# A change to a kernel

A Trainium2 kernel in Tile for eight cores. Each change is traced through the code before it is run; then its result is given, and at the end why.

## The inputs

From the reference program:

~~~python
kernel_name = 'mk_prb_d2_jaxref_r4_36f51a'
~~~

The reference program's inputs, by name, type and shape, before any split over the cores:

~~~text
L0_attn_x: bfloat16 [1, 2048, 512]
L0_attn_wq: bfloat16 [512, 512]
L0_attn_wk: bfloat16 [512, 128]
L0_attn_wv: bfloat16 [512, 128]
L0_attn_wo: bfloat16 [512, 512]
L0_ffn_W_up: bfloat16 [2048, 512]
L0_ffn_W_gate: bfloat16 [2048, 512]
L0_ffn_W_down: bfloat16 [512, 2048]
L1_attn_Wq: bfloat16 [512, 512]
L1_attn_bq: bfloat16 [512]
L1_attn_Wk: bfloat16 [512, 512]
L1_attn_bk: bfloat16 [512]
L1_attn_Wv: bfloat16 [512, 512]
L1_attn_bv: bfloat16 [512]
L1_attn_Wg: bfloat16 [512, 512]
L1_attn_bg: bfloat16 [512]
L1_ffn_Wa: bfloat16 [512, 1536]
L1_ffn_Wp: bfloat16 [512, 512]
L1_ffn_w_std: bfloat16 [16]
L1_ffn_w_rec: bfloat16 [16]
~~~

## The kernel

This version passes the check below.

~~~python
import math
import ml_dtypes
import numpy as np
import concourse.bass as bass
from concourse import mybir
from concourse.kernels.custom_comms.mesh import (
    tile_mesh_allgather_device,
    tile_mesh_alltoall_device,
    tile_mesh_reducescatter_device,
)
F32 = mybir.dt.float32
BF = mybir.dt.bfloat16
FH = mybir.dt.float16
ALU = mybir.AluOpType
ACT = mybir.ActivationFunctionType
AX = mybir.AxisListType
CORES = ("core_a", "core_b", "hbm")
GROUPS = [list(range(8))]
EPS = 1e-5
def input_shard_spec():
    return {
        "L0_attn_wq": (None, CORES),
        "L0_attn_wk": (None, CORES),
        "L0_attn_wv": (None, CORES),
        "L0_ffn_W_up": (CORES, None),
        "L0_ffn_W_gate": (CORES, None),
        "L0_ffn_W_down": (None, CORES),
        "L1_attn_Wq": (CORES, None),
        "L1_attn_Wk": (CORES, None),
        "L1_attn_Wv": (CORES, None),
        "L1_attn_Wg": (CORES, None),
        "L1_attn_bq": (CORES,),
        "L1_attn_bk": (CORES,),
        "L1_attn_bv": (CORES,),
        "L1_attn_bg": (CORES,),
        "L1_ffn_w_std": (CORES,),
        "L1_ffn_w_rec": (CORES,),
    }
def bc(ap, axis, n):
    a = ap.unsqueeze(axis)
    shape = list(a.shape)
    shape[axis] = n
    return a.to_broadcast(shape)
def kernel(tc, ins, outs):
    nc = tc.nc
    out = outs[0]
    x = ins["L0_attn_x"]
    V, S, P, T = nc.vector, nc.scalar, nc.gpsimd, nc.tensor
    eye = np.eye(128, dtype=np.float32)
    idx = np.arange(128)
    upper = (idx[:, None] <= idx[None, :]).astype(np.float32)
    freq = 10000.0 ** (-(np.arange(8, dtype=np.float32) * (2.0 / 16)))
    phase = np.arange(2048, dtype=np.float32)[:, None] * freq[None, :]
    low = np.concatenate([np.arange(64), np.arange(64)])
    mS, mT = np.where(upper.T > 0, 0.0, -1e30), np.where(upper > 0, 0.0, -1e30)
    c_bf = nc.inline_tensor(
        np.concatenate([eye[low], eye[low + 64], mS[low], mS[low + 64], mT[low], mT[low + 64], mS, mT,
                        np.ones((128, 128)), (idx[:, None] == 0) * np.ones((128, 128))], 1).astype(ml_dtypes.bfloat16), name="c_bf")
    c_id = nc.inline_tensor(eye.astype(ml_dtypes.bfloat16), name="c_id")
    c_fh = nc.inline_tensor(eye.astype(np.float16), name="c_fh")
    rope_t = np.stack([np.cos(phase), np.sin(phase)], 1).astype(np.float32)
    rope_t = rope_t.reshape(16, 128, 16).transpose(1, 0, 2).reshape(128, 256)
    c_f32 = nc.inline_tensor(
        np.ascontiguousarray(np.concatenate([upper, np.ones((128, 128)), eye, rope_t], 1).astype(np.float32)), name="c_f32")
    from contextlib import ExitStack
    with ExitStack() as es:
        pool = lambda name, bufs: es.enter_context(tc.tile_pool(name=name, bufs=bufs))
        cp = pool("const", 1)
        p1 = pool("work1", 1)
        p2 = pool("work2", 2)
        p4 = pool("work4", 4)
        pt_pool = pool("pt", 8)
        pst = es.enter_context(tc.psum_pool(name="pst", bufs=2))
        pmm = es.enter_context(tc.psum_pool(name="pmm", bufs=3))
        ppv = es.enter_context(tc.psum_pool(name="ppv", bufs=1))
        def mm():
            return pmm.tile([128, 512], F32, name="mm")
        def mmh(dt):
            return pmm.tile([128, 4, 128], dt, name="mm")
        cid = cp.tile([128, 128], BF, name="cid")
        cfh = cp.tile([128, 128], FH, name="cfh")
        cbf = cp.tile([128, 1280], BF, name="cbf")
        cf = cp.tile([128, 640], F32, name="cf")
        wqkv = cp.tile([128, 4, 96], BF, name="wqkv")
        S.dma_start(out=cid[:], in_=c_id[:, :])
        S.dma_start(out=wqkv[:, :, 0:64], in_=ins["L0_attn_wq"].rearrange("(k p) n -> p k n", p=128))
        S.dma_start(out=wqkv[:, :, 64:80], in_=ins["L0_attn_wk"].rearrange("(k p) n -> p k n", p=128))
        S.dma_start(out=wqkv[:, :, 80:96], in_=ins["L0_attn_wv"].rearrange("(k p) n -> p k n", p=128))
        xs = []
        for ch in range(4):
            t = p2.tile([128, 4, 512], BF, name="xs")
            xr = x[0, ch * 512:(ch + 1) * 512, :].rearrange("(t p) d -> p t d", p=128)
            if ch == 0:
                for h in range(2):
                    nc.sync.dma_start(out=t[:, 2 * h:2 * h + 2], in_=xr[:, 2 * h:2 * h + 2])
                S.dma_start(out=cf[:], in_=c_f32[:, :])
                S.dma_start(out=cfh[:], in_=c_fh[:, :])
                nc.sync.dma_start(out=cbf[:], in_=c_bf[:, :])
            else:
                nc.sync.dma_start(out=t[:], in_=xr)
            xs.append(t)
        idb = cid[:]
        h_e0, h_e1, h_s0, h_s1, h_t0, h_t1, maskS, maskST, onesb, e0 = (cbf[:, i * 128:(i + 1) * 128] for i in range(10))
        idh = cfh[:]
        tri, ones32, id32 = (cf[:, i * 128:(i + 1) * 128] for i in range(3))
        ropet = cf[:, 384:640].rearrange("p (t c f) -> p t c f", t=16, c=2)
        wraw = p1.tile([128, 3584], BF, name="pr1")
        wup = wraw[:, 0:1024].rearrange("p (a b) -> p a b", a=2)
        wgt = wraw[:, 1024:2048].rearrange("p (a b) -> p a b", a=2)
        wdn = wraw[:, 2048:3072].rearrange("p (a b) -> p a b", a=4)
        P.dma_start(out=wup, in_=ins["L0_ffn_W_up"].rearrange("(e p) d -> p e d", p=128))
        P.dma_start(out=wgt, in_=ins["L0_ffn_W_gate"].rearrange("(e p) d -> p e d", p=128))
        P.dma_start(out=wdn, in_=ins["L0_ffn_W_down"].rearrange("(k p) e -> p k e", p=128))
        pid = nc.sync.partition_id()
        pid4 = nc.sync.snap(pid % 4)
        xo = []
        for pc, off in enumerate((pid * 128, pid4 * 128 + 1024, pid4 * 128 + 1536)):
            t = cp.tile([128, 512], BF, name=f"xo{pc}")
            nc.sync.dma_start(out=t[:], in_=x[0, bass.ds(off, 128), :])
            xo.append(t)
        wo = cp.tile([128, 4, 512], BF, name="wo")
        nc.sync.dma_start(out=wo[:], in_=ins["L0_attn_wo"].rearrange("(k p) n -> p k n", p=128))
        wp = cp.tile([128, 4, 512], BF, name="wp")
        nc.sync.dma_start(out=wp[:], in_=ins["L1_ffn_Wp"].rearrange("(k p) n -> p k n", p=128))
        wl = [cp.tile([128, 512], BF, name=f"wl{i}") for i in range(2)]
        for i, nm in enumerate("qkvg"):
            nc.sync.dma_start(out=wl[i // 2][64 * (i % 2):64 * (i % 2) + 64, :], in_=ins["L1_attn_W" + nm][:, :])
        brow = cp.tile([128, 256], BF, name="brow")
        P.memset(brow[:], 0.0)
        for i, nm in enumerate("qkvg"):
            nc.sync.dma_start(out=brow[0:1, 64 * i:64 * i + 64], in_=ins["L1_attn_b" + nm][:].unsqueeze(0))
        wa = ins["L1_ffn_Wa"].rearrange("(k p) n -> p k n", p=128)
        was = cp.tile([128, 4, 192], BF, name="was")
        for o, w, base in ((0, 48, 0), (48, 48, 384), (96, 64, 768), (160, 16, 1280), (176, 16, 1408)):
            nc.sync.dma_start(out=was[:, :, o:o + w], in_=wa[:, :, bass.ds(pid * w + base, w)])
        wsr = cp.tile([128, 2, 2], BF, name="wsr")
        nc.sync.dma_start(out=wsr[:, 0, :], in_=ins["L1_ffn_w_std"][:].partition_broadcast(128))
        nc.sync.dma_start(out=wsr[:, 1, :], in_=ins["L1_ffn_w_rec"][:].partition_broadcast(128))
        zer = cp.tile([128, 512], FH, name="zer")
        P.memset(zer[:], 0.0)
        mhalf = cp.tile([128, 4], F32, name="mhalf")
        V.memset(mhalf[:], -0.5)
        half = cp.tile([128, 4], F32, name="half")
        V.memset(half[:], 0.5)
        cs_ps = mm()
        for k in range(4):
            T.matmul(cs_ps[:, 0:96], lhsT=onesb, rhs=wqkv[:, k, :], start=k == 0, stop=k == 3)
        csum = cp.tile([128, 96], F32, name="csum")
        V.tensor_copy(csum[:], cs_ps[:, 0:96])
        qT0 = [cp.tile([128, 2, 512], BF, name=f"qT_{c}") for c in range(4)]
        qT1 = [None] * 4
        kT0 = [cp.tile([128, 512], BF, name=f"kT0_{c}") for c in range(4)]
        v0 = [cp.tile([128, 4, 17], FH, name=f"v0_{c}") for c in range(4)]
        kT1 = [cp.tile([128, 2, 512], BF, name=f"kT1_{c}") for c in range(4)]
        v1 = [cp.tile([128, 4, 2, 33], FH, name=f"v1_{c}") for c in range(4)]
        xnT = {}
        qa0 = [cp.tile([128, 4, 4, 64], BF, name=f"qa0_{c}") for c in range(2)] * 2
        ka0 = [cp.tile([128, 4, 2, 64], BF, name=f"ka0_{c}") for c in range(2)] * 2
        qa1 = [cp.tile([128, 4, 2, 128], BF, name=f"qa1_{c}") for c in range(2)] * 2
        ka1 = [cp.tile([128, 4, 2, 128], BF, name=f"ka1_{c}") for c in range(2)] * 2
        for c in range(2):
            P.memset(qa0[c][:], 0.0)
            P.memset(ka0[c][:], 0.0)
            P.memset(ka0[c][:, :, :, 48:49], 1.0)
        for c in range(4):
            P.memset(v0[c][:, :, 16:17], 1.0)
        for c in range(2):
            P.memset(qa1[c][:], 0.0)
            P.memset(ka1[c][:], 0.0)
            P.memset(ka1[c][:, :, :, 96:97], 1.0)
        for c in range(4):
            P.memset(v1[c][:, :, :, 32:33], 1.0)
        def ln_stats(src, n):
            st = p2.tile([128, 4, 6], F32, name="bnst")
            mv = p2.tile([128, 4, 2], F32, name="bnmv")
            for t in range(n):
                V.bn_stats(out=st[:, t, :], in_=src[t])
                V.bn_aggr(out=mv[:, t, :], in_=st[:, t, :])
            ve = p2.tile([128, 4], F32, name="ve")
            V.tensor_scalar(ve[:, :n], mv[:, :n, 1], EPS, None, ALU.add)
            rs = p4.tile([128, 4], F32, name="rs")
            P.tensor_tensor(rs[:, :n], ve[:, :n], mhalf[:, :n], ALU.pow)
            nm = p4.tile([128, 4], F32, name="nm")
            V.tensor_scalar(nm[:, :n], mv[:, :n, 0], -1.0, None, ALU.mult)
            return rs, nm
        I32 = mybir.dt.int32
        kmax = {}
        def shift0(ch, rot, qa):
            sq = p1.tile([128, 4, 5, 16], F32, name="sq0")
            V.tensor_tensor(sq[:], rot[:].rearrange("p t (h d) -> p t h d", h=5), rot[:].rearrange("p t (h d) -> p t h d", h=5), ALU.mult)
            ns = p1.tile([128, 4, 5], F32, name="ns0")
            V.tensor_reduce(ns[:], sq[:], AX.X, ALU.add)
            km = p1.tile([128, 1], F32, name="km0")
            V.reduce_max(km[:], ns[:, :, 4], axis=AX.X)
            ps = mm()
            T.transpose(ps[0:1, 0:128], km[:], id32)
            kx = cp.tile([1, 1], F32, name=f"kx{ch}")
            V.reduce_max(kx[:], ps[0:1, 0:128], axis=AX.X)
            if ch:
                V.tensor_tensor(kx[:], kx[:], kmax[ch - 1][:], ALU.max)
            kmax[ch] = kx
            ps = mm()
            T.matmul(ps[:, 0:1], lhsT=ones32[0:1, :], rhs=kx[:], start=True, stop=True)
            kb = p1.tile([128, 1], F32, name="kb0")
            V.tensor_copy(kb[:], ps[:, 0:1])
            b2 = p1.tile([128, 4, 4], F32, name="b20")
            V.tensor_scalar(b2[:], ns[:, :, 0:4], kb[:, 0:1], None, ALU.mult)
            bi = p1.tile([128, 4, 4], I32, name="bi0")
            V.tensor_single_scalar(bi[:], b2[:].bitcast(I32), 1, ALU.logical_shift_right)
            bj = p1.tile([128, 4, 4], I32, name="bj0")
            V.tensor_scalar(bj[:], bi[:], float(0x1FBB4F2E), None, ALU.add)
            bb = bj[:].bitcast(F32)
            c1 = p1.tile([128, 4, 4], F32, name="c10")
            V.tensor_scalar(c1[:], bb, -1.04, 80.0, ALU.mult, ALU.add)
            V.scalar_tensor_tensor(qa[:, :, :, 48], bb, -0.4, c1[:], ALU.mult, ALU.min)
        def front0(ch):
            rs, nm = ln_stats([xs[ch][:, t, :] for t in range(4)], 4)
            xT = p1.tile([128, 4, 512], BF, name="xT")
            xnT[ch] = p2.tile([128, 4, 512], FH, name="xnT")
            for t in range(4):
                ps = mmh(BF)
                for k in range(4):
                    T.transpose(ps[:, k, :], xs[ch][:, t, k * 128:(k + 1) * 128], idb)
                nc.any.tensor_copy(xT[:, :, t * 128:(t + 1) * 128], ps[:])
            ps = mm()
            for t in range(4):
                for k in range(4):
                    T.matmul(ps[:, t * 96:(t + 1) * 96], lhsT=xT[:, k, t * 128:(t + 1) * 128], rhs=wqkv[:, k, :], start=k == 0, stop=k == 3)
            qkv = p1.tile([128, 4, 96], F32, name="qkv")
            for t in range(4):
                V.scalar_tensor_tensor(qkv[:, t, :], csum[:], nm[:, t:t + 1], ps[:, t * 96:(t + 1) * 96], ALU.mult, ALU.add)
            V.tensor_tensor(qkv[:], qkv[:], bc(rs[:], 2, 96), ALU.mult)
            cosr = bc(ropet[:, ch * 4:ch * 4 + 4, 0, :], 2, 5)
            sinr = bc(ropet[:, ch * 4:ch * 4 + 4, 1, :], 2, 5)
            qk = qkv[:, :, 0:80].rearrange("p t (h f c) -> p t h f c", h=5, c=2)
            a, b = qk[:, :, :, :, 0], qk[:, :, :, :, 1]
            rot = p1.tile([128, 4, 80], F32, name="rot")
            rv = rot[:].rearrange("p t (h f c) -> p t h f c", h=5, c=2)
            tm = p1.tile([128, 4, 4, 40], F32, name="ropetmp")
            tv = [tm[:, i].rearrange("p t (h f) -> p t h f", h=5) for i in range(4)]
            V.tensor_tensor(tv[0], a, cosr, ALU.mult)
            V.tensor_tensor(tv[1], b, sinr, ALU.mult)
            V.tensor_tensor(rv[:, :, :, :, 0], tv[0], tv[1], ALU.subtract)
            V.tensor_tensor(tv[2], a, sinr, ALU.mult)
            V.tensor_tensor(tv[3], b, cosr, ALU.mult)
            V.tensor_tensor(rv[:, :, :, :, 1], tv[2], tv[3], ALU.add)
            V.tensor_scalar(rot[:, :, 0:64], rot[:, :, 0:64], 0.25, None, ALU.mult)
            qa, ka = qa0[ch], ka0[ch]
            q4 = rot[:, :, 0:64].rearrange("p t (h d) -> p t h d", h=4)
            k4 = rot[:, :, 64:80]
            V.tensor_copy(qa[:, :, :, 0:16], q4)
            P.tensor_copy(qa[:, :, :, 32:48], qa[:, :, :, 0:16])
            V.tensor_tensor(qa[:, :, :, 16:32], q4, qa[:, :, :, 0:16], ALU.subtract)
            V.tensor_copy(ka[:, :, 0, 0:16], k4)
            V.tensor_tensor(ka[:, :, 0, 32:48], k4, ka[:, :, 0, 0:16], ALU.subtract)
            P.tensor_copy(ka[:, :, 0, 16:32], ka[:, :, 0, 0:16])
            P.tensor_copy(ka[:, :, 1, 0:48], ka[:, :, 0, 0:48])
            P.tensor_copy(v0[ch][:, :, 0:16], qkv[:, :, 80:96])
            shift0(ch, rot, qa)
            for pr in range(2):
                ps = mmh(BF)
                for t in range(4):
                    T.transpose(ps[:, t, :], qa[:, t, 2 * pr:2 * pr + 2, :].rearrange("p h c -> p (h c)"), idb)
                nc.any.tensor_copy(qT0[ch][:, pr, :], ps[:].rearrange("p t r -> p (t r)"))
            ps = mmh(BF)
            for t in range(4):
                T.transpose(ps[:, t, :], ka[:, t].rearrange("p h c -> p (h c)"), idb)
            nc.any.tensor_copy(kT0[ch][:], ps[:].rearrange("p t r -> p (t r)"))
            for t in range(4):
                xn = p2.tile([128, 512], FH, name="xn")
                V.tensor_scalar(xn[:], xs[ch][:, t, :], nm[:, t:t + 1], rs[:, t:t + 1], ALU.add, ALU.mult)
                ps = mmh(FH)
                for k in range(4):
                    T.transpose(ps[:, k, :], xn[:, k * 128:(k + 1) * 128], idh)
                nc.any.tensor_copy(xnT[ch][:, :, t * 128:(t + 1) * 128], ps[:])
        def attn(layer, b, slab, dst, exact=True):
            if layer == 0:
                heads, qT, kT, vv, qa, vw = 2, qT0, kT0, v0, qa0, 17
            else:
                heads, qT, kT, vv, qa, vw = 1, qT1, kT1, v1, qa1, 33
            rows = 128 // heads
            mcol = 48 if layer == 0 else 96
            nk = 4 * b + 4
            def kT_ap(r, c):
                return kT[c][r * rows:(r + 1) * rows, :] if layer == 0 else kT[c][:, slab, :]
            if not exact:
                qm = qT[b][:, slab, :]
            else:
                for ti in range(4):
                    for r in range(heads):
                        mp = p4.tile([128, 5], F32, name="mp")
                        n = 0
                        for c in range(b + 1):
                            w = 512 if c < b else 128 * (ti + 1)
                            ps = mm()
                            T.matmul(ps[:, :w], lhsT=qT[b][r * rows:(r + 1) * rows, slab, ti * 128:(ti + 1) * 128], rhs=kT_ap(r, c)[:, :w],
                                     start=True, stop=c < b)
                            if c == b and layer == 1:
                                T.matmul(ps[:, w - 128:w], lhsT=idb, rhs=maskS, start=False, stop=True)
                            if c == b and layer == 0:
                                rr = slice(r * 64, r * 64 + 64)
                                T.matmul(ps[:, w - 128:w], lhsT=h_e0[rr, :], rhs=h_s0[rr, :], start=False, stop=False)
                                T.matmul(ps[:, w - 128:w], lhsT=h_e1[rr, :], rhs=h_s1[rr, :], start=False, stop=True)
                            V.reduce_max(mp[:, n:n + 1], ps[:, :w], axis=AX.X)
                            n += 1
                        qs = qa[b][:, ti, 2 * slab + r, :] if layer == 0 else qa[b][:, ti, slab, :]
                        V.tensor_reduce(qs[:, mcol:mcol + 1], mp[:, :n], AX.X, ALU.max, negate=True)
                ps = mmh(BF)
                for t in range(4):
                    src = qa[b][:, t, 2 * slab:2 * slab + 2, :].rearrange("p h c -> p (h c)") if layer == 0 else qa[b][:, t, slab, :]
                    T.transpose(ps[:, t, :], src, idb)
                qmt = p2.tile([128, 512], BF, name="qm")
                V.tensor_copy(qmt[:], ps[:].rearrange("p t r -> p (t r)"))
                qm = qmt[:]
            pv = ppv.tile([128, 4, heads, vw], F32, name="pv")
            T.matmul(pv[:].rearrange("p t h c -> p (t h c)"), lhsT=zer[:, 0:128], rhs=zer[:, 0:4 * heads * vw], start=True, stop=False, skip_group_check=True)
            def pv_add(j, r, p_):
                va = vv[j // 4][:, j % 4, :] if layer == 0 else vv[j // 4][:, j % 4, slab, :]
                for ti in range(max(0, j - 4 * b), 4):
                    T.matmul(pv[:, ti, r, :], lhsT=p_[:, ti * 128:(ti + 1) * 128], rhs=va, start=False,
                             stop=j == 4 * b + ti, skip_group_check=True)
            if layer == 0:
                for j in range(nk):
                    d = j - 4 * b
                    c0 = 128 * d if d > 0 else 0
                    st = pst.tile([128, 2, 512], F32, name="st")
                    for r in range(2):
                        T.matmul(st[:, r, c0:], lhsT=kT_ap(r, j // 4)[:, (j % 4) * 128:(j % 4) * 128 + 128], rhs=qm[r * 64:(r + 1) * 64, c0:], start=True, stop=d < 0)
                    if d >= 0:
                        for r in range(2):
                            rr = slice(r * 64, r * 64 + 64)
                            T.matmul(st[:, r, c0:c0 + 128], lhsT=h_e0[rr, :], rhs=h_t0[rr, :], start=False, stop=False)
                            T.matmul(st[:, r, c0:c0 + 128], lhsT=h_e1[rr, :], rhs=h_t1[rr, :], start=False, stop=True)
                    p_ = pt_pool.tile([128, 2, 512], FH if exact else BF, name="pt")
                    S.activation(p_[:, :, c0:], st[:, :, c0:], ACT.Exp)
                    for r in range(2):
                        pv_add(j, r, p_[:, r, :])
            else:
                for j0 in range(0, nk, 2):
                    st = pst.tile([128, 2, 512], F32, name="st")
                    p_ = pt_pool.tile([128, 2, 512], FH, name="pt")
                    for jj in range(2):
                        j = j0 + jj
                        d = j - 4 * b
                        c0 = 128 * d if d > 0 else 0
                        T.matmul(st[:, jj, c0:], lhsT=kT_ap(0, j // 4)[:, (j % 4) * 128:(j % 4) * 128 + 128], rhs=qm[:, c0:], start=True, stop=d < 0)
                        if d >= 0:
                            T.matmul(st[:, jj, c0:c0 + 128], lhsT=idb, rhs=maskST, start=False, stop=True)
                            S.activation(p_[:, jj, c0:], st[:, jj, c0:], ACT.Exp)
                    if j0 < 4 * b:
                        S.activation(p_[:], st[:], ACT.Exp)
                    for jj in range(2):
                        pv_add(j0 + jj, 0, p_[:, jj, :])
            rec = p2.tile([128, 4, heads, 1], F32, name=f"rec{layer}")
            V.reciprocal(rec[:], pv[:, :, :, vw - 1:vw])
            V.tensor_tensor(dst, pv[:, :, :, 0:vw - 1], rec[:].to_broadcast([128, 4, heads, vw - 1]), ALU.mult)
        ffn = {}
        PIECE = (0, 0, 1, 2)
        def slot(ch):
            return (0, 4, 0, 4)[ch]
        def ffn_prep():
            sums = cp.tile([128, 4], F32, name="fsum")
            V.memset(sums[:], 0.0)
            for i, w in enumerate((wup, wgt, wdn)):
                V.tensor_reduce(sums[:, i:i + 1], w, AX.XY, ALU.add, apply_absolute_value=True)
            allsums = cp.tile([128, 8, 4], F32, name="fsums")
            tile_mesh_allgather_device(tc, allsums[:], sums[:], "R p f -> S p R f", replica_groups=GROUPS, stream="s")
            ps = mm()
            T.matmul(ps[:, 0:32], lhsT=ones32, rhs=allsums[:].rearrange("p r f -> p (r f)"), start=True, stop=True)
            sc = cp.tile([128, 4], F32, name="fsc")
            V.tensor_reduce(sc[:], ps[:, 0:32].rearrange("p (r f) -> p f r", r=8), AX.X, ALU.add)
            V.tensor_scalar(sc[:], sc[:], 1.0 / (2048 * 512), 1e-8, ALU.mult, ALU.add)
            th = cp.tile([128, 2, 4], F32, name="fth")
            V.tensor_scalar(th[:, 0, :], sc[:], 0.5, None, ALU.mult)
            V.tensor_scalar(th[:, 1, :], sc[:], -0.5, None, ALU.mult)
            osc = cp.tile([128, 1], F32, name="osc")
            V.tensor_tensor(osc[:], sc[:, 0:1], sc[:, 1:2], ALU.mult)
            V.tensor_tensor(osc[:], osc[:], sc[:, 2:3], ALU.mult)
            V.tensor_scalar(osc[:], osc[:], 0.5, None, ALU.mult)
            ffn["osc"] = osc
            ffn["hup"] = th[:, 0, 0:1]
            for i, (w, nm) in enumerate(((wup, "u"), (wgt, "g"), (wdn, "d"))):
                neg = p2.tile([128, 1024], BF, name="tmp2k")
                q = p2.tile([128, 1024], BF, name="tmp2k")
                wf = wraw[:, i * 1024:(i + 1) * 1024]
                V.tensor_scalar(neg[:], wf, th[:, 1, i:i + 1], None, ALU.is_lt)
                V.scalar_tensor_tensor(q[:], wf, th[:, 0, i:i + 1], neg[:], ALU.is_gt, ALU.subtract)
                if nm != "d":
                    wT = cp.tile([128, 4, 256], BF, name="wT" + nm)
                    for e in range(2):
                        ps = mmh(BF)
                        for k in range(4):
                            T.transpose(ps[:, k, :], q[:, e * 512 + k * 128:e * 512 + (k + 1) * 128], idb)
                        nc.any.tensor_copy(wT[:, :, e * 128:(e + 1) * 128], ps[:])
                else:
                    wT = cp.tile([128, 2, 512], BF, name="wT" + nm)
                    for e in range(2):
                        ps = mmh(BF)
                        for k in range(4):
                            T.transpose(ps[:, k, :], q[:, k * 256 + e * 128:k * 256 + (e + 1) * 128], idb)
                        nc.any.tensor_copy(wT[:, e, :], ps[:].rearrange("p k d -> p (k d)"))
                ffn[nm] = wT
        def ffn_chunk(ch, part):
            hid = p2.tile([128, 2, 512], BF, name="hid")
            for e in range(2):
                up = mm()
                for k in range(4):
                    T.matmul(up[:], lhsT=ffn["u"][:, k, e * 128:(e + 1) * 128], rhs=xnT[ch][:, k, :], start=k == 0, stop=k == 3)
                th = p1.tile([128, 512], F32, name="fth")
                S.activation(th[:], up[:], ACT.Tanh, scale=ffn["hup"])
                sl = p1.tile([128, 512], F32, name="fsl")
                V.scalar_tensor_tensor(sl[:], th[:], 1.0, up[:], ALU.add, ALU.mult)
                gt = mm()
                for k in range(4):
                    T.matmul(gt[:], lhsT=ffn["g"][:, k, e * 128:(e + 1) * 128], rhs=xnT[ch][:, k, :], start=k == 0, stop=k == 3)
                V.tensor_tensor(hid[:, e, :], sl[:], gt[:], ALU.mult)
            for t in range(4):
                dn = mm()
                for e in range(2):
                    T.matmul(dn[:], lhsT=hid[:, e, t * 128:(t + 1) * 128], rhs=ffn["d"][:, e, :], start=e == 0, stop=e == 1)
                V.tensor_scalar(part[:, slot(ch) + t, :], dn[:], ffn["osc"][:, 0:1], None, ALU.mult)
        w1 = cp.tile([128, 4, 448], BF, name="w1")
        cs1 = cp.tile([128, 4, 32], F32, name="cs1")
        def prep1():
            for i in range(2):
                ps = mmh(BF)
                for k in range(4):
                    T.transpose(ps[:, k, :], wl[i][:, k * 128:(k + 1) * 128], idb)
                nc.any.tensor_copy(w1[:, :, i * 128:(i + 1) * 128], ps[:])
            ra = cp.tile([128, 2, 2], F32, name="ra")
            P.tensor_scalar(ra[:, 0, :], wsr[:, 1, :], 0.1, None, ALU.is_gt)
            P.tensor_scalar(ra[:, 1, :], ra[:, 0, :], -1.0, 1.0, ALU.mult, ALU.add)
            sq = cp.tile([128, 2, 2], F32, name="sq1")
            P.tensor_scalar(sq[:], wsr[:], 1e-8, None, ALU.max)
            P.tensor_tensor(sq[:].rearrange("p a b -> p (a b)"), sq[:].rearrange("p a b -> p (a b)"), half[:], ALU.pow)
            for h in range(2):
                ql = was[:, :, 160 + 8 * h:168 + 8 * h]
                kl = was[:, :, 176 + 8 * h:184 + 8 * h]
                P.tensor_copy(w1[:, :, 256 + 32 * h:280 + 32 * h], was[:, :, 24 * h:24 * h + 24])
                P.tensor_copy(w1[:, :, 320 + 32 * h:344 + 32 * h], was[:, :, 48 + 24 * h:72 + 24 * h])
                t = p1.tile([128, 4, 4, 8], F32, name="seltmp")
                P.tensor_scalar(t[:, 0], kl, ra[:, 0, h:h + 1], None, ALU.mult)
                P.tensor_scalar(t[:, 1], ql, ra[:, 1, h:h + 1], None, ALU.mult)
                P.tensor_scalar(t[:, 2], ql, ra[:, 0, h:h + 1], None, ALU.mult)
                P.tensor_scalar(t[:, 3], kl, ra[:, 1, h:h + 1], None, ALU.mult)
                P.tensor_tensor(w1[:, :, 280 + 32 * h:288 + 32 * h], t[:, 0], t[:, 1], ALU.add)
                P.tensor_tensor(w1[:, :, 344 + 32 * h:352 + 32 * h], t[:, 2], t[:, 3], ALU.add)
                isq = 1.0 / math.sqrt(32.0)
                for (o, a, w) in ((0, 0, 24), (24, 1, 8)):
                    src = sq[:, a, h:h + 1].to_broadcast([128, w])
                    P.tensor_copy(cs1[:, 2 + h, o:o + w], src)
                    P.tensor_scalar(cs1[:, h, o:o + w], src, isq, None, ALU.mult)
            P.tensor_copy(w1[:, :, 384:448], was[:, :, 96:160])
        x1 = {}
        def mid(pc, o_rcv, ffn_sum):
            ps = mmh(FH)
            of = o_rcv[:].rearrange("p r c -> p (r c)")
            for k in range(4):
                T.transpose(ps[:, k, :], of[:, k * 128:(k + 1) * 128], idh)
            oT = p1.tile([128, 4, 128], FH, name="oT")
            V.tensor_copy(oT[:], ps[:])
            acc = mm()
            for k in range(4):
                T.matmul(acc[:], lhsT=oT[:, k, :], rhs=wo[:, k, :], start=k == 0, stop=k == 3)
            base = p2.tile([128, 512], F32, name="tmp2k")
            P.tensor_tensor(base[:], xo[pc][:], ffn_sum[:], ALU.add)
            x1[pc] = cp.tile([128, 512], F32, name=f"x1_{pc}")
            V.tensor_tensor(x1[pc][:], base[:], acc[:], ALU.add)
            rs, nm = ln_stats([x1[pc][:]], 1)
            xn = p2.tile([128, 512], FH, name="xn")
            V.tensor_scalar(xn[:], x1[pc][:], nm[:, 0:1], rs[:, 0:1], ALU.add, ALU.mult)
            ps = mmh(FH)
            for k in range(4):
                T.transpose(ps[:, k, :], xn[:, k * 128:(k + 1) * 128], idh)
            mine = p1.tile([128, 512], FH, name="xn1mine")
            V.tensor_copy(mine[:], ps[:].rearrange("p k r -> p (k r)"))
            every = p2.tile([128, 8, 512], FH, name="big8")
            tile_mesh_allgather_device(tc, every[:], mine[:], "R p f -> S p R f", replica_groups=GROUPS, stream="a")
            return every
        kvacc = cp.tile([128, 64], F32, name="kvacc")
        kv_state = {"n": 0}
        def front1(ch, every):
            snd = snds[PIECE[ch]]
            qT1[ch] = cp.tile([128, 2, 512], BF, name=f"qT_{ch}")
            pr = p1.tile([128, 4, 448], F32, name="pr1")
            for t in range(4):
                R = slot(ch) + t
                ps = mm()
                for k in range(4):
                    T.matmul(ps[:, 0:448], lhsT=every[:, R, k * 128:(k + 1) * 128], rhs=w1[:, k, :], start=k == 0, stop=False)
                T.matmul(ps[:, 0:256], lhsT=e0, rhs=brow[:], start=False, stop=True)
                nc.any.tensor_copy(pr[:, t, :], ps[:, 0:448])
            th = p1.tile([128, 4, 64], F32, name="gth")
            S.activation(th[:], pr[:, :, 192:256], ACT.Tanh, scale=0.5)
            kv = p1.tile([128, 4, 64], F32, name="kv")
            P.tensor_tensor(kv[:], pr[:, :, 64:128], pr[:, :, 128:192], ALU.mult)
            u = p1.tile([128, 4, 64], F32, name="gu")
            V.scalar_tensor_tensor(u[:], th[:], 1.0, pr[:, :, 0:64], ALU.add, ALU.mult)
            cum = mm()
            for t in range(4):
                first = kv_state["n"] == 0
                T.matmul(cum[:, t * 64:(t + 1) * 64], lhsT=tri, rhs=kv[:, t, :], start=True, stop=first)
                if not first:
                    T.matmul(cum[:, t * 64:(t + 1) * 64], lhsT=ones32, rhs=kvacc[:], start=False, stop=True)
                if first:
                    P.tensor_copy(kvacc[:], kv[:, t, :])
                else:
                    P.tensor_tensor(kvacc[:], kvacc[:], kv[:, t, :], ALU.add)
                kv_state["n"] += 1
            s0 = slot(ch)
            V.scalar_tensor_tensor(snd[:, s0:s0 + 4, 0:64], cum[:, 0:256].rearrange("p (t c) -> p t c", t=4), 0.5, u[:], ALU.mult, ALU.mult)
            P.tensor_copy(v1[ch][:, :, :, 0:32], pr[:, :, 384:448].rearrange("p t (h d) -> p t h d", h=2))
            qs = p2.tile([128, 4, 4, 32], F32, name="tmp2k")
            V.tensor_tensor(qs[:], pr[:, :, 256:384].rearrange("p t (h d) -> p t h d", h=4), bc(cs1[:], 1, 4), ALU.mult)
            qa, ka = qa1[ch], ka1[ch]
            q, k = qs[:, :, 0:2, :], qs[:, :, 2:4, :]
            V.memset(qa[:, :, :, 96:97], 0.0)
            V.tensor_copy(qa[:, :, :, 0:32], q)
            P.tensor_copy(qa[:, :, :, 64:96], qa[:, :, :, 0:32])
            V.tensor_tensor(qa[:, :, :, 32:64], q, qa[:, :, :, 0:32], ALU.subtract)
            V.tensor_copy(ka[:, :, :, 0:32], k)
            P.tensor_copy(ka[:, :, :, 32:64], ka[:, :, :, 0:32])
            V.tensor_tensor(ka[:, :, :, 64:96], k, ka[:, :, :, 0:32], ALU.subtract)
            for src, dst in ((qa, qT1[ch]), (ka, kT1[ch])):
                for h in range(2):
                    ps = mmh(BF)
                    for t in range(4):
                        T.transpose(ps[:, t, :], src[:, t, h, :], idb)
                    nc.any.tensor_copy(dst[:, h, :], ps[:].rearrange("p t r -> p (t r)"))
        def tail(pc, rcv):
            ps = mmh(FH)
            for k in range(4):
                T.transpose(ps[:, k, :], rcv[:, 1, 2 * k:2 * k + 2, :].rearrange("p r c -> p (r c)"), idh)
            yT = p1.tile([128, 4, 128], FH, name="yT")
            V.tensor_copy(yT[:], ps[:])
            acc = mm()
            for k in range(4):
                T.matmul(acc[:], lhsT=yT[:, k, :], rhs=wp[:, k, :], start=k == 0, stop=k == 3)
            base = p2.tile([128, 8, 64], F32, name="tmp2k")
            P.tensor_tensor(base[:], x1[pc][:].rearrange("p (r c) -> p r c", r=8), rcv[:, 0], ALU.add)
            fo = p1.tile([128, 512], BF, name="fo")
            V.tensor_tensor(fo[:], base[:].rearrange("p r c -> p (r c)"), acc[:], ALU.add)
            fin = p2.tile([128, 8, 512], BF, name="big8")
            tile_mesh_allgather_device(tc, fin[:], fo[:], "R p f -> S p R f", replica_groups=GROUPS, stream="a")
            r0, n, s0 = ((0, 8, 0), (1024, 4, 0), (1536, 4, 4))[pc]
            nc.sync.dma_start(out=out[0, r0:r0 + 128 * n, :].rearrange("(r p) d -> p r d", p=128), in_=fin[:, s0:s0 + n, :])
        def l0_attn(ch):
            s0 = slot(ch)
            for pr in range(2):
                attn(0, ch, pr, osnd[PIECE[ch]][:, s0:s0 + 4, 32 * pr:32 * pr + 32].rearrange("p t (h d) -> p t h d", h=2), exact=False)
        def l0_exchange(pc):
            tile_mesh_alltoall_device(tc, orcv[pc][:], osnd[pc][:], replica_groups=GROUPS, stream="a")
        def ffn_exchange(pc):
            part = p2.tile([128, 8, 512], BF, name="big8")
            if pc:
                P.memset(part[:, 4 - slot(pc + 1):8 - slot(pc + 1), :], 0.0)
            for ch in ((0, 1), (2,), (3,))[pc]:
                ffn_chunk(ch, part)
            tile_mesh_reducescatter_device(tc, fsum[pc][:], part[:].rearrange("p s f -> p (s f)"), "R p (S f) -> S p f", replica_groups=GROUPS)
        def l1_attn(ch):
            s0 = slot(ch)
            for h in range(2):
                attn(1, ch, h, snds[PIECE[ch]][:, s0:s0 + 4, 64 + 32 * h:96 + 32 * h].unsqueeze(2))
        def l1_out(pc):
            tile_mesh_alltoall_device(tc, rcvs[pc][:], snds[pc][:], "R p S (a c) -> S p a R c", sizes={"a": 2}, replica_groups=GROUPS, stream="a")
            tail(pc, rcvs[pc])
        osnd = [cp.tile([128, 8, 64], FH, name=f"osnd{pc}") for pc in range(3)]
        orcv = [p2.tile([128, 8, 64], FH, name="orcv") for pc in range(3)]
        fsum = [cp.tile([128, 512], BF, name=f"fsum{pc}") for pc in range(3)]
        snds = [cp.tile([128, 8, 128], FH, name=f"snd{pc}") for pc in range(3)]
        rcvs = [p2.tile([128, 2, 8, 64], FH, name="rcv") for pc in range(3)]
        for pc in (1, 2):
            z = 4 - slot(pc + 1)
            P.memset(osnd[pc][:, z:z + 4, :], 0.0)
            P.memset(snds[pc][:, z:z + 4, :], 0.0)
        front0(0)
        l0_attn(0)
        front0(1)
        l0_attn(1)
        ffn_prep()
        l0_exchange(0)
        ffn_exchange(0)
        front0(2)
        l0_attn(2)
        prep1()
        ev0 = mid(0, orcv[0], fsum[0])
        front1(0, ev0)
        front1(1, ev0)
        l0_exchange(1)
        ffn_exchange(1)
        front0(3)
        l0_attn(3)
        ev1 = mid(1, orcv[1], fsum[1])
        l1_attn(0)
        l0_exchange(2)
        ffn_exchange(2)
        l1_attn(1)
        l1_out(0)
        front1(2, ev1)
        l1_attn(2)
        ev2 = mid(2, orcv[2], fsum[2])
        l1_out(1)
        front1(3, ev2)
        l1_attn(3)
        l1_out(2)
~~~

## The check

Each version is built for the chip and then run in the instruction-level simulator with its race detector on. The run must end, and the outputs must be finite and agree with the reference within bounds. A version can fail by a data race, a semaphore race, a deadlock, NaN or inf, wrong values, a read of memory that it has not written, or a refusal by the build. The simulator fills memory that was never written with NaN and refuses most reads of bytes that still belong to an earlier tile. Tile gives a tile its slot at its first write; tiles of one tag take their slots in the order in which the code first writes them, while other ready work may be reordered; a deadlock over slots is found when the kernel is built. The race detector takes semaphore waits and drains, with what follows from them, as order. Queue order serves between TensorE's matmuls and transposes, except in the row-tile case below; on another engine it does not order a compute instruction's write after an earlier compute instruction's read, whatever the distance. It also counts as data races, when nothing orders them, two engines on one PSUM bank and 32-partition quadrant, reads included; two matmuls from different row tiles of one tiling mode into one bank and quadrant; and two Pool instructions in which different Q7 cores both read or both write the same 16 partitions, the cores being counted from each operand's start partition. A wait on an engine's compute instruction covers its earlier compute instructions. Most reads of SBUF or PSUM bytes last written under another tensor's name are refused, padding included.

## Change 1, to the kernel above

~~~diff
--- before.py
+++ after.py
@@ -86,19 +86,18 @@
         S.dma_start(out=wqkv[:, :, 0:64], in_=ins["L0_attn_wq"].rearrange("(k p) n -> p k n", p=128))
         S.dma_start(out=wqkv[:, :, 64:80], in_=ins["L0_attn_wk"].rearrange("(k p) n -> p k n", p=128))
         S.dma_start(out=wqkv[:, :, 80:96], in_=ins["L0_attn_wv"].rearrange("(k p) n -> p k n", p=128))
-        xs = []
-        for ch in range(4):
+        xs = {}
+        def load_x(ch):
             t = p2.tile([128, 4, 512], BF, name="xs")
             xr = x[0, ch * 512:(ch + 1) * 512, :].rearrange("(t p) d -> p t d", p=128)
-            if ch == 0:
-                for h in range(2):
-                    nc.sync.dma_start(out=t[:, 2 * h:2 * h + 2], in_=xr[:, 2 * h:2 * h + 2])
-                S.dma_start(out=cf[:], in_=c_f32[:, :])
-                S.dma_start(out=cfh[:], in_=c_fh[:, :])
-                nc.sync.dma_start(out=cbf[:], in_=c_bf[:, :])
-            else:
-                nc.sync.dma_start(out=t[:], in_=xr)
-            xs.append(t)
+            nc.sync.dma_start(out=t[:], in_=xr)
+            xs[ch] = t
+        load_x(0)
+        S.dma_start(out=cf[:], in_=c_f32[:, :])
+        S.dma_start(out=cfh[:], in_=c_fh[:, :])
+        nc.sync.dma_start(out=cbf[:], in_=c_bf[:, :])
+        for ch in range(1, 4):
+            load_x(ch)
         idb = cid[:]
         h_e0, h_e1, h_s0, h_s1, h_t0, h_t1, maskS, maskST, onesb, e0 = (cbf[:, i * 128:(i + 1) * 128] for i in range(10))
         idh = cfh[:]
@@ -149,6 +148,8 @@
         V.tensor_copy(csum[:], cs_ps[:, 0:96])
         qT0 = [cp.tile([128, 2, 512], BF, name=f"qT_{c}") for c in range(4)]
         qT1 = [None] * 4
+        den = cp.tile([128, 4, 2, 4, 2], F32, name="den")
+        mode = {"exact": False}
         kT0 = [cp.tile([128, 512], BF, name=f"kT0_{c}") for c in range(4)]
         v0 = [cp.tile([128, 4, 17], FH, name=f"v0_{c}") for c in range(4)]
         kT1 = [cp.tile([128, 2, 512], BF, name=f"kT1_{c}") for c in range(4)]
@@ -256,7 +257,10 @@
             P.tensor_copy(ka[:, :, 0, 16:32], ka[:, :, 0, 0:16])
             P.tensor_copy(ka[:, :, 1, 0:48], ka[:, :, 0, 0:48])
             P.tensor_copy(v0[ch][:, :, 0:16], qkv[:, :, 80:96])
-            shift0(ch, rot, qa)
+            if mode["exact"]:
+                V.memset(qa[:, :, :, 48:49], 0.0)
+            else:
+                shift0(ch, rot, qa)
             for pr in range(2):
                 ps = mmh(BF)
                 for t in range(4):
@@ -352,7 +356,12 @@
                     for jj in range(2):
                         pv_add(j0 + jj, 0, p_[:, jj, :])
             rec = p2.tile([128, 4, heads, 1], F32, name=f"rec{layer}")
-            V.reciprocal(rec[:], pv[:, :, :, vw - 1:vw])
+            if not exact:
+                V.tensor_copy(den[:, b, slab].unsqueeze(3), pv[:, :, :, vw - 1:vw])
+                V.tensor_scalar(rec[:], pv[:, :, :, vw - 1:vw], 1e-30, None, ALU.max)
+                V.reciprocal(rec[:], rec[:])
+            else:
+                V.reciprocal(rec[:], pv[:, :, :, vw - 1:vw])
             V.tensor_tensor(dst, pv[:, :, :, 0:vw - 1], rec[:].to_broadcast([128, 4, heads, vw - 1]), ALU.mult)
         ffn = {}
         PIECE = (0, 0, 1, 2)
@@ -547,7 +556,7 @@
         def l0_attn(ch):
             s0 = slot(ch)
             for pr in range(2):
-                attn(0, ch, pr, osnd[PIECE[ch]][:, s0:s0 + 4, 32 * pr:32 * pr + 32].rearrange("p t (h d) -> p t h d", h=2), exact=False)
+                attn(0, ch, pr, osnd[PIECE[ch]][:, s0:s0 + 4, 32 * pr:32 * pr + 32].rearrange("p t (h d) -> p t h d", h=2), exact=mode["exact"])
         def l0_exchange(pc):
             tile_mesh_alltoall_device(tc, orcv[pc][:], osnd[pc][:], replica_groups=GROUPS, stream="a")
         def ffn_exchange(pc):
@@ -573,33 +582,57 @@
             z = 4 - slot(pc + 1)
             P.memset(osnd[pc][:, z:z + 4, :], 0.0)
             P.memset(snds[pc][:, z:z + 4, :], 0.0)
-        front0(0)
-        l0_attn(0)
-        front0(1)
-        l0_attn(1)
-        ffn_prep()
-        l0_exchange(0)
-        ffn_exchange(0)
-        front0(2)
-        l0_attn(2)
-        prep1()
-        ev0 = mid(0, orcv[0], fsum[0])
-        front1(0, ev0)
-        front1(1, ev0)
-        l0_exchange(1)
-        ffn_exchange(1)
-        front0(3)
-        l0_attn(3)
-        ev1 = mid(1, orcv[1], fsum[1])
-        l1_attn(0)
-        l0_exchange(2)
-        ffn_exchange(2)
-        l1_attn(1)
-        l1_out(0)
-        front1(2, ev1)
-        l1_attn(2)
-        ev2 = mid(2, orcv[2], fsum[2])
-        l1_out(1)
-        front1(3, ev2)
-        l1_attn(3)
-        l1_out(2)
+        def run(exact):
+            mode["exact"] = exact
+            kv_state["n"] = 0
+            if exact:
+                for ch in range(4):
+                    load_x(ch)
+            front0(0)
+            l0_attn(0)
+            front0(1)
+            l0_attn(1)
+            if not exact:
+                ffn_prep()
+            l0_exchange(0)
+            ffn_exchange(0)
+            front0(2)
+            l0_attn(2)
+            if not exact:
+                prep1()
+            ev0 = mid(0, orcv[0], fsum[0])
+            front1(0, ev0)
+            front1(1, ev0)
+            l0_exchange(1)
+            ffn_exchange(1)
+            front0(3)
+            l0_attn(3)
+            ev1 = mid(1, orcv[1], fsum[1])
+            l1_attn(0)
+            l0_exchange(2)
+            ffn_exchange(2)
+            l1_attn(1)
+            l1_out(0)
+            front1(2, ev1)
+            l1_attn(2)
+            ev2 = mid(2, orcv[2], fsum[2])
+            l1_out(1)
+            front1(3, ev2)
+            l1_attn(3)
+            l1_out(2)
+        run(False)
+        dmin = cp.tile([128, 1], F32, name="dmin")
+        V.tensor_reduce(dmin[:], den[:].rearrange("p a b c d -> p (a b c d)"), AX.X, ALU.min)
+        dall = cp.tile([128, 8], F32, name="dall")
+        tile_mesh_allgather_device(tc, dall[:], dmin[:], "R p f -> S p (R f)", replica_groups=GROUPS, stream="s")
+        V.tensor_reduce(dmin[:], dall[:], AX.X, ALU.min)
+        ps = mm()
+        T.transpose(ps[0:1, 0:128], dmin[:], id32)
+        dfl = cp.tile([1, 4], F32, name="dfl")
+        V.tensor_reduce(dfl[:, 0:1], ps[0:1, 0:128], AX.X, ALU.min)
+        V.tensor_scalar(dfl[:, 1:2], dfl[:, 0:1], 1e-30, None, ALU.is_lt)
+        fl = cp.tile([1, 1], I32, name="fl")
+        V.tensor_copy(fl[:], dfl[:, 1:2])
+        flag = nc.values_load(fl[0:1, 0:1], min_val=0, max_val=1)
+        with tc.If(flag > 0):
+            run(True)
~~~

### Trace

1. Hunks in order.
 - `xs` becomes a dict filled by `load_x(ch)` (tag "xs", p2, two slots). The two half loads of chunk 0 become one DMA; the constant loads keep their place after chunk 0.
 - `den` ([128,4,2,4,2] F32, 256 B) and `mode` are added in or beside the const pool.
 - `front0` picks `V.memset(qa[:, :, :, 48:49], 0.0)` or `shift0`.
 - `attn`: the non-exact branch copies the denominators to `den`, clamps into `rec`, and inverts in place.
 - `l0_attn` passes `exact=mode["exact"]`.
 - The schedule moves into `run(exact)`, called once plainly and once under `tc.If(flag > 0)`. Between them: `dmin`, an allgather into `dall`, a transpose, `dfl`, `fl` and `values_load`.

2. Loads. Are there still two "xs" slots in a legal order? `load_x(0)` to `load_x(3)` first write in order 0, 1, 2, 3. Chunk 2 waits for chunk 0, whose last reader is `front0(0)`. In the second run `load_x` creates new tiles, so the first-run ones are not held past `front0(3)`. `xs[ch] = t` is set before each read. This place is sound.

3. `den`. Shape check: `den[:, b, slab]` is [128,4,2], and `.unsqueeze(3)` gives [128,4,2,1], equal to `pv[:, :, :, 16:17]` with heads = 2. Is all of `den` written before the reduction? b takes 0 to 3 and slab 0 to 1 across four `l0_attn` calls of two `pr` each, all non-exact in `run(False)`; layer 1 uses the default `exact=True` and skips it. 4 × 2 × 8 = 64 floats, all written.

4. The clamp. `V.tensor_scalar(rec[:], pv[...], 1e-30, None, ALU.max)` has one PSUM input and an SBUF output, and the in-place reciprocal follows on SBUF. Both are legal on VectorE, with the dependency generated from the accesses.

5. Flag path. `T.transpose(ps[0:1, 0:128], dmin[:], id32)` repeats the shape of `km` in `shift0`. `dfl[:, 0:1]` is written before the `is_lt` that reads it, and `fl` is written before `values_load`. `dall` is [128,8], filled by eight ranks of one float. No byte here is read before its write. How the mesh collectives behave inside `tc.If` is not printed, so nothing rests on it.

6. Tiles made once but used in both runs. `run(True)` is traced at build whatever the flag turns out to be, so its accesses count among each tile's accessors. A slot is given at first write and freed by a release that depends on all accessors. Which tiles share a tag with fewer slots than tiles?
 - `qT0[c]`: `cp.tile([128, 2, 512], BF, name=f"qT_{c}")`, with `qT1[ch] = cp.tile([128, 2, 512], BF, name=f"qT_{ch}")` in `front1`; `cp = pool("const", 1)` has one slot.
 - `orcv = [p2.tile(..., name="orcv") for pc in range(3)]`: three tiles, two slots.
 - `rcvs`: likewise, three tiles on two slots.
 - `wraw` under "pr1" in p1, shared with `pr` of `front1`.

7. "pr1". Is `wraw` touched again in the second run? Its readers are in `ffn_prep`, which is guarded by `if not exact:`. It is released after the first `ffn_prep`, and `pr` of `front1(0)` takes the slot. The guard closes this one.

8. "qT_0", first run. `front0(0)` writes `qT0[0]` and takes the only slot; `l0_attn(0)` reads it through `qm = qT[b][:, slab, :]`. Before the change that was the last access, so the slot came free before `front1(0, ev0)` wrote `qT1[0]`.
 After the change, `run(True)` calls `front0(0)` again, which executes `nc.any.tensor_copy(qT0[ch][:, pr, :], ...)` on the same tile object, and `l0_attn(0)` reads it again. The release of `qT0[0]` therefore follows accesses inside the If.
 In `run(False)`, `front1(0, ev0)` needs the slot for `qT1[0]`. Can the If come earlier? It needs `flag`, and its body reuses objects such as `osnd[0]`, `fsum[0]` and `kvacc` after the first run's accesses. In particular its `l1_attn` and `l1_out(0)` write `snds[0]` and `rcvs[0]` after the first run's accesses to them. The first `l1_attn(0)` writes `snds[0]` only after reading `qT1[0]`, and the If is one scheduling unit. So `qT1[0]` waits for the release of `qT0[0]`, that release waits for the If, and the If waits for the first run, which needs `qT1[0]`. The cycle is closed.

9. "orcv" independently. `l0_exchange(0)` and `l0_exchange(1)` fill both slots. `l0_exchange(2)` in `run(False)` first writes `orcv[2]`, which must wait for `orcv[0]` or `orcv[1]`; both tiles are written and read again by `l0_exchange` and `mid` in `run(True)`. The If also uses `orcv[2]` after the first run's use. It is the same cycle, and it does not depend on how names become tags between two statements. `rcvs[2]` in `l1_out(2)` repeats it.

10. The other second-run tiles: `x1[pc] = cp.tile(...)`, `every`, `part` and `fin` are fresh objects per call, and each has its first-run readers finished earlier. `ra`, `w1`, `cs1` and `ffn` weights are only read again. `kx` is not made when exact. Nothing new blocks on these.

11. Weighing. The operands of steps 3 to 5 look legal, so tracing should reach scheduling. The slot cycle of steps 8 and 9 is certain on every schedule, does not depend on the flag's value, and is found while slots are assigned at build, before any simulated data. The forecast is a deadlock over slots, first at "qT_0"; a refusal of some call inside the If is the lesser possibility.

Verdict before the run: it deadlocks (chance of passing: 3 in 100).

### Result

The version deadlocked.

~~~text
concourse.bass_interp.DeadlockException: Deadlock detected!
Tile xn_2056 (needed by I-2057, InstTensorScalarPtr from kernel.py::275) is waiting for a slot of tag 'xn' (without tag= or offset=, a tile's tag is its name) of pool 'work2' (bufs=2); all of that tag's slots are held by xn_2040, xn_2048.
Tile pv_2291 (needed by I-2292, InstMatmult from kernel.py::320) is waiting for a slot of tag 'pv' (without tag= or offset=, a tile's tag is its name) of pool 'ppv' (bufs=1); all of that tag's slots are held by pv_2072.
Tile qT_0_1688 (needed by I-1752, BassInstAnyTensorCopy from kernel.py::538) is waiting for a slot of tag 'qT_0' (without tag= or offset=, a tile's tag is its name) of pool 'const' (bufs=1); all of that tag's slots are held by qT_0_188.
Tile big8_2682 (needed by I-2683, InstMemset from kernel.py::565) is waiting for a slot of tag 'big8' (without tag= or offset=, a tile's tag is its name) of pool 'work2' (bufs=2); all of that tag's slots are held by big8_1861, big8_2545.
Tile mm_1837 (needed by I-1838, InstMatmult from kernel.py::537) is waiting for a slot of tag 'mm' (without tag= or offset=, a tile's tag is its name) of pool 'pmm' (bufs=3); all of that tag's slots are held by mm_1747, mm_1753, mm_1831.
Tile qT_1_1771 (needed by I-1836, BassInstAnyTensorCopy from kernel.py::538) is waiting for a slot of tag 'qT_1' (without tag= or offset=, a tile's tag is its name) of pool 'const' (bufs=1); all of that tag's slots are held by qT_1_189.
If the tiles on a line above must be live at the same time, raise bufs= for their tag or give some of them another tag.
Core 0, ins I-1839, InstMatmult from kernel.py::537 deadlocked waiting for instruction I-1838, InstMatmult from kernel.py::537 to start in instruction I-1839
Core 0, ins I-1840, InstMatmult from kernel.py::537 deadlocked waiting for instruction I-1838, InstMatmult from kernel.py::537 to start in instruction I-1840
[cut]
~~~

## Trying a fix

Steps 8 and 9 found it: qT_0_1688, the `qT1[0]` of `front1`, waits on qT_0_188, and qT_1_1771 on qT_1_189, both `qT0` tiles kept alive by `run(True)`. The xn, pv, big8 and mm lines are likely followers. A repair needs new `qT0`, `orcv` and `rcvs` tiles in each run.

~~~diff
--- before.py
+++ after.py
@@ -147,5 +147,5 @@
         csum = cp.tile([128, 96], F32, name="csum")
         V.tensor_copy(csum[:], cs_ps[:, 0:96])
-        qT0 = [cp.tile([128, 2, 512], BF, name=f"qT_{c}") for c in range(4)]
+        qT0 = [None] * 4
         qT1 = [None] * 4
         den = cp.tile([128, 4, 2, 4, 2], F32, name="den")
@@ -216,4 +216,5 @@
             V.scalar_tensor_tensor(qa[:, :, :, 48], bb, -0.4, c1[:], ALU.mult, ALU.min)
         def front0(ch):
+            qT0[ch] = cp.tile([128, 2, 512], BF, name=f"qT_{ch}")
             rs, nm = ln_stats([xs[ch][:, t, :] for t in range(4)], 4)
             xT = p1.tile([128, 4, 512], BF, name="xT")
@@ -559,4 +560,5 @@
                 attn(0, ch, pr, osnd[PIECE[ch]][:, s0:s0 + 4, 32 * pr:32 * pr + 32].rearrange("p t (h d) -> p t h d", h=2), exact=mode["exact"])
         def l0_exchange(pc):
+            orcv[pc] = p2.tile([128, 8, 64], FH, name="orcv")
             tile_mesh_alltoall_device(tc, orcv[pc][:], osnd[pc][:], replica_groups=GROUPS, stream="a")
         def ffn_exchange(pc):
@@ -572,11 +574,12 @@
                 attn(1, ch, h, snds[PIECE[ch]][:, s0:s0 + 4, 64 + 32 * h:96 + 32 * h].unsqueeze(2))
         def l1_out(pc):
+            rcvs[pc] = p2.tile([128, 2, 8, 64], FH, name="rcv")
             tile_mesh_alltoall_device(tc, rcvs[pc][:], snds[pc][:], "R p S (a c) -> S p a R c", sizes={"a": 2}, replica_groups=GROUPS, stream="a")
             tail(pc, rcvs[pc])
         osnd = [cp.tile([128, 8, 64], FH, name=f"osnd{pc}") for pc in range(3)]
-        orcv = [p2.tile([128, 8, 64], FH, name="orcv") for pc in range(3)]
+        orcv = [None] * 3
         fsum = [cp.tile([128, 512], BF, name=f"fsum{pc}") for pc in range(3)]
         snds = [cp.tile([128, 8, 128], FH, name=f"snd{pc}") for pc in range(3)]
-        rcvs = [p2.tile([128, 2, 8, 64], FH, name="rcv") for pc in range(3)]
+        rcvs = [None] * 3
         for pc in (1, 2):
             z = 4 - slot(pc + 1)
~~~

Each tile's last access now lies in its own run, so `qT1[0]` waits only for the first `l0_attn(0)`, and `orcv[2]` only for the first `mid(0, ...)`. Tags, shapes and slot counts stay, so the space total does not grow. The remaining risk is what the deadlock hid: collectives inside `tc.If`, with their counts and buffers, and the flag path. A pass is more likely than not. Chance of passing: 62 in 100.

The patched version passed the check.

The pass bears out the cause: per-run tiles end the deadlock, and the patch cures the fault with no part of the change given up. `qT0`, `orcv` and `rcvs` were renewed together, so no run tests the `orcv` and `rcvs` hunks apart from the `qT0` hunks. The run does not show whether `run(True)` executed, and the patched version was not run on a chip.

## Why change 1 failed

Tile releases a tile only after all its accessors, those traced inside an If included. That is the deciding rule. In the passing kernel `qT0[0]` was last read by `l0_attn(0)`, so its slot was free before `front1(0, ev0)` wrote `qT1[0]`; the straight schedule, traced once, protected the shared name.

On a chip. The build stops while the instructions are being ordered, so no program exists and nothing reaches a chip.

The trace in hindsight. The forecast was right, and by the real cause: steps 8 and 9 decide it, and the message prints step 8's wait.

One detail is false. Step 10 says "`ra`, `w1`, `cs1` and `ffn` weights are only read again"; `ra` is used only inside `prep1`, which `if not exact:` skips, so the second run never touches it. The 64 floats of `den` recount correctly.

Step 9's second cycle, on `orcv` and `rcvs`, follows from three tiles on two slots together with their second use inside the If, but the printed lines name neither tag, and no run tested it alone. The patched version removes both cycles at once. Its pass agrees with the rule that accesses traced under an If delay a release.

To carry over. When a schedule is wrapped in a function and traced a second time, list the tiles made outside it that share a tag with fewer slots than tiles; a later use of the old object, even under an If, moves its release past the first run's need for the slot.
